# A change to a kernel

A Trainium2 kernel in raw Bass for eight cores. Each change is traced through the code before it is run; then its result is given, and at the end why.

## The inputs

The reference program's inputs, by name, type and shape, before any split over the cores:

~~~text
x: float32 [2, 2048, 512]
ctx_1024: float32 [2, 77, 512]
mask_SxS_ik1: int32 [2048, 2048]
mask_BxS2_ik0: int32 [2, 77]
L0_xattn_q_w: float32 [512, 512]
L0_xattn_q_b: float32 [512]
L0_xattn_k_w: float32 [512, 512]
L0_xattn_k_b: float32 [512]
L0_xattn_v_w: float32 [512, 512]
L0_xattn_v_b: float32 [512]
L0_xattn_o_w: float32 [512, 512]
L0_xattn_o_b: float32 [512]
L0_xattn_cq_w: float32 [512, 512]
L0_xattn_cq_b: float32 [512]
L0_xattn_ck_w: float32 [512, 512]
L0_xattn_ck_b: float32 [512]
L0_xattn_cv_w: float32 [512, 512]
L0_xattn_cv_b: float32 [512]
L0_xattn_co_w: float32 [512, 512]
L0_xattn_co_b: float32 [512]
L0_xattn_lin1_w: float32 [512, 2048]
L0_xattn_lin1_b: float32 [2048]
L0_xattn_lin2_w: float32 [2048, 512]
L0_xattn_lin2_b: float32 [512]
L0_xattn_ln1_g: float32 [512]
L0_xattn_ln1_b: float32 [512]
L0_xattn_ln2_g: float32 [512]
L0_xattn_ln2_b: float32 [512]
L0_xattn_ln3_g: float32 [512]
L0_xattn_ln3_b: float32 [512]
L1_xattn_Wq: float32 [512, 1024]
L1_xattn_bq: float32 [1024]
L1_xattn_Wk: float32 [512, 1024]
L1_xattn_bk: float32 [1024]
L1_xattn_Wv: float32 [512, 1024]
L1_xattn_bv: float32 [1024]
L1_xattn_Wo: float32 [1024, 512]
L1_xattn_bo: float32 [512]
L1_xattn_gamma: float32 [512]
L1_xattn_beta: float32 [512]
~~~

## The kernel

This version passes the check below. Parts that the changes do not touch are left out, as marked.

~~~python
from contextlib import ExitStack
import concourse.bass as bass
from concourse import mybir
F32 = mybir.dt.float32
F32R = mybir.dt.float32r
BF16 = mybir.dt.bfloat16
I32 = mybir.dt.int32
ALU = mybir.AluOpType
ACT = mybir.ActivationFunctionType
AX = mybir.AxisListType
CORES = 8
P = 128
B, S, D = 2, 2048, 512
SHARE = B * S // CORES
PER_BATCH = S // SHARE
T = SHARE // P
KC = D // P
KEYS = 512
NB = S // KEYS
KT = KEYS // P
WT = 3
WIN = WT * P
OPEN = S - WIN
# ... lines 24 to 30 left out
BANK = 512
UNIT = KC * BANK
KB = 1024
REGION_KB = 152
JH = P // HD0
# ... lines 36 to 42 stand in the diff
LAGS = 4, 9, 11, 12, 13, 15, 16
class Banks:
    def __init__(self, psum, ready, read):
        self.psum, self.ready, self.read = psum, ready, read
        self.at, self.fills, self.turn, self.last = {}, [0] * 8, 0, [None] * 8
    def plan(self, names, banks=None, wide=False):
        for i, name in enumerate(names):
            assert name not in self.at
            if banks is None:
                bank, self.turn = self.turn, (self.turn + 1) % 8
            else:
                bank = banks[i]
            taken = (bank, bank + 1) if wide else (bank,)
            earlier = sorted({self.last[b] for b in taken if self.last[b]})
            self.fills[bank] += 1
            self.at[name] = len(self.at), bank, self.fills[bank], earlier
            for b in taken:
                self.last[b] = bank, self.fills[bank]
# ... lines 61 to 75 left out
    def made(self, name):
        return self.at[name][0] + 1
# ... lines 78 to 83 left out
class Ring:
    def __init__(self, raw, halves, loaded, hi_done, split):
        self.raw, self.halves, self.loaded, self.hi_done, self.split = raw, halves, loaded, hi_done, split
        self.units, self.index, self.pieces, self.whole = [], {}, {}, [0, 0]
        self.n_split = 0
    def add(self, name, src, is_split, done, pieces=None):
        u = self.index[name] = len(self.units)
        if pieces:
            self.pieces[name] = pieces
        else:
            self.whole[u % 2] += 1
        self.units.append((src, self.n_split if is_split else None, done, self.whole[u % 2]))
        self.n_split += is_split
# ... lines 97 to 110 stand in the diff
        u = self.index[name]
        if u >= 2:
            _, s, done, _ = self.units[u - 2]
            if s is None:
# ... lines 115 to 117 left out
        sp.dma_start(self.raw[u % 2][:, :, :].rearrange("p c n -> p (c n)"), self.units[u][0]).then_inc(
            self.loaded[u % 2], 16)
    def round(self, eng, name, parts=range(KC), copy=False):
        u = self.index[name]
        s = self.units[u][1]
        if 0 in parts and s >= 2:
            eng.wait_ge(*[x for x in self.units if x[1] == s - 2][0][2])
        for c in parts:
            self.arrived(eng, name, c)
            hi, src = self.halves[s % 2][0][:, c, :], self.raw[u % 2][:, c, :]
            if copy:
                eng.tensor_copy(hi, src).then_inc(self.hi_done[s % 2], 1)
            else:
                eng.activation(hi, src, ACT.Copy).then_inc(self.hi_done[s % 2], 1)
    def rest(self, eng, name, parts=range(KC)):
        u = self.index[name]
        s = self.units[u][1]
        for c in parts:
            eng.wait_ge(self.hi_done[s % 2], self.split_value(s, c))
            eng.tensor_tensor(self.halves[s % 2][1][:, c, :], self.raw[u % 2][:, c, :],
                              self.halves[s % 2][0][:, c, :].bitcast(F32), ALU.subtract).then_inc(
                                  self.split[s % 2], 1)
    def wait_split(self, pe, name, c):
        s = self.units[self.index[name]][1]
        pe.wait_ge(self.split[s % 2], self.split_value(s, c))
    def all_split(self, name):
        s = self.units[self.index[name]][1]
# ... lines 145 to 147 left out
    def of(self, name):
        return self.halves[self.units[self.index[name]][1] % 2]
    def raw_of(self, name):
        return self.raw[self.index[name] % 2]
class Core:
    def __init__(self, nc, ctx, a, out):
# ... lines 154 to 156 left out
        psum = ctx.enter_context(nc.psum_tensor("psum", [P, 8, BANK], F32))
        self.banks = Banks(psum, self.sem("bank_ready"), [self.sem(f"bank{b}_read") for b in range(8)])
    def sem(self, name):
        return self.ctx.enter_context(self.nc.semaphore(name))
# ... lines 161 to 167 left out
    def at(self, name, kb, shape, dt=F32):
        return self.nc.alloc_sbuf_tensor_at(name, shape, dt, offset=self.region + int(kb * KB))
    def halves_at(self, name, kb, shape):
# ... lines 171 to 173 left out
        return [self.at(f"{name}_hi", kb, shape, F32R), self.at(f"{name}_lo", kb + size / KB, shape, F32R)]
def attention_order():
    for t in range(WT):
        for c in range(KC):
            yield "value", (t, c)
            if t == WT - 1 and c > 0:
# ... lines 180 to 190 left out
    yield "near", 11
    for s in range(SLOTS):
        yield "score", s
        j, r = divmod(s, WT * KC)
# ... lines 195 to 201 stand in the diff
                yield "weigh", (j - 1, 2)
                yield "sum", (j - 1, 0)
                yield "sum", (j - 1, 1)
            if r == 7:
# ... lines 206 to 219 left out
def cross_order(blocks, amid, ahead=0):
    pieces = 2 * blocks
    turn, weigh, product, total, norm, flip, flipped = LAGS
    late = ((("flipped", 0), flipped + pieces), *((("weigh", b), weigh + 2 * b) for b in range(blocks)),
            *((("out", p), product + p) for p in range(pieces)), (("sum", 0), total + pieces),
            (("norm", 0), norm + pieces), (("flip", 0), flip + pieces))
    for i in range(-ahead, 4 * T + flipped - 3 + pieces):
# ... lines 227 to 234 left out
class Setup:
    def __init__(self, k):
# ... lines 237 to 241 left out
        self.made = k.sem("constants_made")
        self.columns_in, self.context_in = k.sem("columns_in"), k.sem("context_in")
# ... lines 244 to 252 left out
    def tensor_warm(self, pe):
        pe.wait_ge(self.made, self.MADE)
        for n in range(WARM):
# ... lines 256 to 260 left out
COLUMN, COLUMNS = {}, 0
for _name, _n in (("q", 4), ("k", 4), ("cq", 4), ("ck", 4), ("lin1", 16), ("q1", 8), ("k1", 8)):
    COLUMN[_name] = COLUMNS
    COLUMNS += _n
# ... lines 265 to 273 stand in the diff
        self.mask_in = [k.sem(f"mask{b}_in") for b in range(NB)]
        self.row_in, self.first_in = k.sem("window_row_in"), k.sem("first_row_in")
        self.bias_made = k.sem("window_bias_made")
        self.seen, self.step = k.sem("mask_seen"), k.sem("choice_step")
    def sync_row(self, sp):
        sp.dma_start(self.row[:, :], self.k.a["mask_first"].unsqueeze(0)).then_inc(self.row_in, 16)
    def sync_first(self, sp):
        sp.dma_start(self.first[:, :], self.k.a["mask_first"].partition_broadcast(P)).then_inc(self.first_in, 16)
    def sync_mask(self, sp, b):
        sp.dma_start(self.mask[b][:, :, :].rearrange("p t n -> p (t n)"),
                     self.k.a["mask_blocks"][b * P:(b + 1) * P, :]).then_inc(self.mask_in[b], 16)
# ... lines 285 to 288 left out
    def vector_look(self, dve, b):
        dve.wait_ge(self.mask_in[b], 16)
        part = self.mask[b][:, :, :] if b < NB - 1 else self.mask[b][:, :, 0:KEYS - WIN]
        dve.tensor_reduce(self.least[:, b:b + 1], part, AX.XY, ALU.min, apply_absolute_value=True).then_inc(
            self.seen, 1)
    def vector_window(self, dve):
# ... lines 295 to 307 stand in the diff
                                 ALU.add).then_inc(self.step, 1)
        dve.wait_ge(self.step, 2)
        dve.scalar_tensor_tensor(self.bad[:, 0:1], self.least[:, NB + 1:NB + 2], 0.0, self.bad[:, 1:2],
                                 ALU.not_equal, ALU.add).then_inc(self.step, 1)
    def tensor(self, pe):
        banks = self.k.banks
# ... lines 314 to 319 left out
        banks = self.k.banks
# ... lines 321 to 324 left out
class Projections:
    def __init__(self, k, setup, choice):
        self.k, self.setup, self.choice = k, setup, choice
        self.x_raw = k.at("own_x_t", 84, [P, KC, SHARE])
        self.x = k.halves_at("own_xt", 92, [P, KC, SHARE])
        self.wx_raw = k.at("window_x", 120, [P, KC, WIN])
        self.wx = k.halves_at("window_xt", 108, [P, KC, WIN])
        self.nat = {"q": k.halves_at("query_chunks", 0, [P, KC, SHARE]), "k": k.halves_at("key_chunks", 120, [P, KC, WIN])}
        self.q = k.at("q_stack", 16, [P, JH, KC, SHARE], F32R)
# ... lines 334 to 340 stand in the diff
        self.q_hi, self.k_hi = k.sem("q_hi"), k.sem("k_hi")
        self.v_row_in = k.sem("v_row_in")
        self.rows_one = k.sem("stack_rows_one")
        self.stacks_in = [k.sem(f"stacks{j}_in") for j in range(JH)]
# ... lines 345 to 352 stand in the diff
        sp.dma_start(self.v_row[:, :], self.k.a["v_b"].partition_broadcast(P)).then_inc(self.v_row_in, 16)
    def evicted(self, sp, name):
        banks = self.k.banks
        for o in range(KC):
            sp.wait_ge(banks.read_of(f"{name}{o}"), banks.drained(f"{name}{o}"))
    def stack(self, sp, name, dst, parts, j):
        for part, h in enumerate(parts):
            sp.dma_start(dst[part * HD0:(part + 1) * HD0, j, :, :].bitcast(F32),
                         self.nat[name][h][j * HD0:(j + 1) * HD0, :, :].bitcast(F32)).then_inc(
                             self.stacks_in[j], 16)
    STACKED = 16 * 7
# ... lines 364 to 367 left out
    def sync_bias(self, sp, j):
        sp.wait_ge(self.rows_one, 2 * j + 2)
        sp.wait_ge(self.choice.bias_made, 1)
        sp.dma_start(self.keys[96:97, j, :, :].bitcast(F32),
                     self.choice.bias[:, :].unsqueeze(1).to_broadcast([1, KC, WIN])).then_inc(self.stacks_in[j], 16)
# ... lines 373 to 392 left out
    def tensor_v(self, pe, t, c):
# ... lines 394 to 396 left out
        if t == 0:
            k.ring.wait_split(pe, "v", c)
        last = product(pe, out, [h[:, c, t * P:(t + 1) * P] for h in self.wx], [h[:, c, :] for h in w],
                       c == 0, c == KC - 1)
# ... lines 401 to 408 stand in the diff
        act.wait_ge(k.banks.ready, k.banks.made(f"{name}{o}"))
        col = COLUMN[name] + o
        width = self.WIDTH[name]
# ... lines 412 to 424 left out
    def vector_x(self, dve, c):
        dve.wait_ge(self.x_hi, c + 1)
        dve.tensor_tensor(self.x[1][:, c, :], self.x_raw[:, c, :], self.x[0][:, c, :].bitcast(F32),
# ... lines 428 to 454 left out
class Context:
    def __init__(self, k, setup, name, heads, hd, k_units, v_units, kb, row_kb, raw_kb):
        self.k, self.setup, self.name, self.hd = k, setup, name, hd
        self.raw = {unit: k.at(f"{unit}_raw", kb8, [P, KC, BANK]) for unit, kb8 in raw_kb.items()}
        self.raw_in = {unit: k.sem(f"{unit}_raw_in") for unit in self.raw}
# ... lines 460 to 462 left out
        self.keys = k.at(f"{name}_keys", kb, [P, self.ng, CTX]) if kb else k.keep(f"{name}_keys", [P, self.ng, CTX])
        self.v = (k.at(f"{name}_values", kb + 2.5, [CTX, self.w]) if kb
                  else k.keep(f"{name}_values", [CTX, self.w]))
        self.row = k.at(f"{name}_v_row", row_kb, [CTX, self.w])
        self.row_in = k.sem(f"{name}_v_row_in")
    def sync(self, sp, unit):
        sp.dma_start(self.raw[unit][:, :, :].rearrange("p c n -> p (c n)"), self.k.a["weights"][WEIGHT[unit]]).then_inc(
            self.raw_in[unit], 16)
    def weights(self, pe, unit):
        if unit in self.raw:
            pe.wait_ge(self.raw_in[unit], 16)
            return self.raw[unit]
        self.k.ring.wait_raw(pe, unit)
        return self.k.ring.raw_of(unit)
    def plan_k(self, units=None, banks=None):
        self.k.banks.plan([f"{self.name}_k{u}" for u in units or range(len(self.k_units))], banks)
    def plan_v(self, units=None, banks=None):
        self.k.banks.plan([f"{self.name}_v{u}" for u in units or range(len(self.v_units))], banks)
    def tensor_k(self, pe, units=None):
# ... lines 482 to 496 left out
    def tensor_v(self, pe, units=None):
        for u in units or range(len(self.v_units)):
# ... lines 499 to 508 left out
    def vector_k(self, dve, units=None):
        banks = self.k.banks
        for u in units or range(len(self.k_units)):
# ... lines 512 to 518 left out
    def vector_v(self, dve):
        banks = self.k.banks
        dve.wait_ge(self.row_in, 16)
        for u in range(len(self.v_units)):
            name = f"{self.name}_v{u}"
            dve.wait_ge(banks.ready, banks.made(name))
            dve.tensor_tensor(self.v[:, u * BANK:(u + 1) * BANK], banks.bank(name)[0:CTX, :],
                              self.row[:, u * BANK:(u + 1) * BANK], ALU.add).then_inc(banks.read_of(name), 1)
class Attention:
    SCALE = float(HD0) ** -0.5
    def __init__(self, k, setup, proj, choice, context):
        self.k, self.setup, self.proj, self.choice, self.context = k, setup, proj, choice, context
        self.weights = [k.at(f"weights{c}", 84 + 8 * c, [P, KC, SHARE]) for c in range(WT)]
        self.both = k.at("weights_added", 108, [P, KC, SHARE])
        self.av, self.sums, self.spread = (
            k.at(n, kb, [P, SHARE]) for n, kb in (("weighed", 78), ("sum_rows", 80), ("inverse_spread", 82)))
        self.quotient = k.at("att_quotient", 116, [P, SHARE])
# ... lines 536 to 538 left out
        self.rows_in = [k.sem(f"most_rows{j}_in") for j in range(JH)]
        self.added, self.weighed = k.sem("weights_added"), k.sem("weighed")
        self.repeated = k.sem("inverse_repeated")
        self.hi_done, self.split = k.sem("att_hi"), k.sem("att_split")
        self.out = proj.nat["q"]
        banks = k.banks
        for what, n in attention_order():
            if what == "value" and n[1] == KC - 1:
                banks.plan([f"v{n[0]}"], [4 + n[0]])
            elif what == "key" and n == KC - 1:
                context.plan_k((0,), [7])
            elif what == "context_value" and n == KC - 1:
                context.plan_v((0,), [4])
# ... lines 552 to 558 stand in the diff
                banks.plan([f"av{n[0]}"], [6])
            elif what == "sum" and n[1] == (1 if n[0] < JH - 1 else WT - 1):
                banks.plan([f"sum{n[0]}"], [7 if n[0] < JH - 1 else 3])
            elif what == "turn":
                banks.plan([f"t{n}"], [7])
            elif what == "spread":
                banks.plan([f"i{n}"], [7])
                if n == JH - 1:
                    banks.read_twice(f"i{n}")
            elif what == "verdict":
                banks.plan(["verdict"], [0])
    def tensor(self, pe):
        banks, proj, ident = self.k.banks, self.proj, self.setup.ident
        for what, n in attention_order():
# ... lines 573 to 578 left out
            elif what == "near":
                j, r = divmod(n, KC * T // 2)
                if r == 0:
                    pe.wait_ge(proj.stacks_in[j], proj.STACKED)
# ... lines 583 to 585 left out
                for i in range(2):
                    o, qt = divmod(2 * r + i, T)
                    last = pe.matmul(out[:, i, 0:WIN], proj.q[0:BIASED_ROWS, j, o, qt * P:(qt + 1) * P],
# ... lines 589 to 597 left out
            elif what == "score":
                j, kt, o = n // (WT * KC), n // KC % WT, n % KC
                if kt == 0 and o == 0:
                    pe.wait_ge(self.rows_in[j], 16)
# ... lines 602 to 604 left out
            elif what == "weigh":
                j, kt = n
                out = banks.claim(pe, f"av{j}") if kt == 0 else banks.bank(f"av{j}")
                if j == 0 and kt == 0:
                    for t in range(WT):
                        pe.wait_ge(banks.read_of(f"v{t}"), banks.drained(f"v{t}"))
                self.wait_exp(pe, (j * WT + kt + 1) * KC - 1)
                for o in range(KC):
                    h = o * JH + j
                    last = pe.matmul(out[o * HD0:(o + 1) * HD0, :], proj.v[:, kt, h * HD0:(h + 1) * HD0],
                                     self.weights[kt][:, o, :], start=kt == 0, stop=kt == WT - 1)
                last.then_inc(*((self.weighed, 1) if kt < WT - 1 else (banks.ready, 1)))
            elif what == "sum":
# ... lines 618 to 620 left out
                if ends:
                    src = self.weights[part]
                    self.wait_exp(pe, (j * WT + part + 1) * KC - 1)
# ... lines 624 to 626 left out
                else:
                    src = self.weights[WT - 1]
                stop = part == (WT - 1 if ends else 1)
# ... lines 630 to 646 left out
            elif what == "verdict":
                self.choice.tensor(pe)
    def exp(self, act, n):
        banks = self.k.banks
        j, kt, o = n // (WT * KC), n // KC % WT, n % KC
        act.wait_ge(banks.ready, banks.made(f"s{n}"))
        if j > 0 and o == 0:
            if kt < WT - 1:
                act.wait_ge(self.weighed, (j - 1) * (WT - 1) + kt + 1)
# ... lines 656 to 660 left out
    def wait_exp(self, eng, n):
        for name in (f"s{n}", f"s{n - 1}"):
            eng.wait_ge(self.k.banks.read_of(name), self.k.banks.drained(name))
    def scalar_rows(self, act, j):
        banks = self.k.banks
        act.wait_ge(banks.ready, banks.made(f"m{j}"))
        if j >= 2:
            act.wait_ge(self.rows_in[j - 2], 16)
        act.activation(self.most_row[j % 2][:, :], banks.bank(f"m{j}")[0:KC * T, 0:P], ACT.Copy).then_inc(
            banks.read_of(f"m{j}"), 1)
    def scalar_send(self, act, j):
        banks = self.k.banks
        act.wait_ge(self.proj.rows_one, 2 * j + 2)
        act.wait_ge(banks.read_of(f"m{j}"), banks.drained(f"m{j}"))
        act.dma_start(self.proj.q[97:98, j, :, :].bitcast(F32).rearrange("a o n -> a (o n)"),
                      self.most_row[j % 2][:, :].bitcast(F32)).then_inc(self.rows_in[j], 16)
    def scalar_av(self, act, j):
        banks = self.k.banks
        act.wait_ge(banks.ready, banks.made(f"av{j}"))
        if j > 0:
            act.wait_ge(banks.read_of(f"i{j - 1}"), banks.drained(f"i{j - 1}"))
        act.activation(self.av[:, :], banks.bank(f"av{j}"), ACT.Copy).then_inc(banks.read_of(f"av{j}"), 1)
# ... lines 683 to 688 stand in the diff
        if j == 0:
            for i in range(JH):
                act.wait_ge(self.proj.stacks_in[i], self.proj.STACKED)
        if j < JH - 1:
# ... lines 693 to 695 left out
        for half in range(2):
            cols = slice(half * SHARE // 2, (half + 1) * SHARE // 2)
            act.wait_ge(banks.read_of(f"i{j}"), banks.drained(f"i{j}") + half)
            act.activation(self.out[0][:, j, cols], self.quotient[:, cols], ACT.Copy).then_inc(self.hi_done, 1)
    def vector_near(self, dve, n):
        banks = self.k.banks
        j, r = divmod(n, KC * T // 2)
        dve.wait_ge(banks.ready, banks.made(f"n{n}"))
        dve.tensor_reduce(self.most[j][:, 2 * r:2 * r + 2], banks.pair(f"n{n}")[:, :, 0:WIN], AX.X, ALU.max,
                          negate=True).then_inc(banks.read_of(f"n{n}"), 1)
    def vector_invert(self, dve, j):
        banks = self.k.banks
# ... lines 708 to 713 left out
    def vector_divide(self, dve, j):
        banks = self.k.banks
# ... lines 716 to 723 left out
        for half in range(2):
            cols = slice(half * SHARE // 2, (half + 1) * SHARE // 2)
            dve.tensor_tensor(self.quotient[:, cols], self.av[:, cols], banks.bank(f"i{j}")[:, cols],
                              ALU.mult).then_inc(banks.read_of(f"i{j}"), 1)
    def lo_last(self, dve):
        j = JH - 1
        for half in range(2):
            cols = slice(half * SHARE // 2, (half + 1) * SHARE // 2)
# ... lines 732 to 734 left out
    def lo(self, eng, j):
        eng.wait_ge(self.hi_done, j + 1)
        eng.tensor_tensor(self.out[1][:, j, :], self.quotient[:, :], self.out[0][:, j, :].bitcast(F32),
                          ALU.subtract).then_inc(self.split, 1)
    def gpsimd_add(self, pool, j, o):
        banks = self.k.banks
        self.wait_exp(pool, (j * WT + 1) * KC + o)
# ... lines 742 to 745 left out
class AllKeys:
    SCALE = Attention.SCALE
    def __init__(self, k, setup, proj):
        self.k, self.setup, self.out = k, setup, proj.nat["q"]
        self.keys, self.v = k.at("all_keys", 30, [P, KC, S]), k.at("all_values", 62, [P, S // P, D])
        self.q, self.w, self.x = (k.at(f"all_{n}", kb, [P, KC, BANK]) for n, kb in (("q", 94), ("w", 102), ("x", 110)))
        self.weights, self.mask = k.at("all_weights", 118, [P, S]), k.at("all_mask", 126, [P, NB, KEYS], I32)
        self.weights_t = k.at("all_weights_t", 134, [P, S // P, P])
        self.bias, self.v_row = k.at("all_mask_bias", 142, [P, S], BF16), k.at("all_v_row", 146, [P, D])
        self.lows, self.low, self.sum, self.inverse = (
            k.at(f"all_{n}", 148 + i / 16, [P, w])
            for i, (n, w) in enumerate((("lows", NB), ("low", 1), ("sum", 1), ("inverse", 1))))
        self.banks = Banks(k.banks.psum, k.sem("all_ready"), [k.sem(f"all_bank{b}_read") for b in range(8)])
        self.jobs = [("q", 0)] + [("k", b) for b in range(NB)] + [("v", b) for b in range(NB)]
        self.units = [(qt, o, j) for qt in range(T) for o in range(KC) for j in range(JH)]
# ... lines 761 to 764 left out
        self.w_in, self.x_in, self.row_in, self.mask_in = (k.sem(f"all_{n}_in") for n in ("w", "x", "v_row", "mask"))
        self.biased, self.lowest, self.exped, self.inverted, self.normed, self.hi_done = (
            k.sem(f"all_{n}") for n in ("mask_bias_made", "lowest", "exp_done", "inverted", "normed", "hi_done"))
    def sync(self, sp):
        banks, a = self.banks, self.k.a
        sp.dma_start(self.v_row[:, :], a["v_b"].partition_broadcast(P)).then_inc(self.row_in, 16)
        for n, (name, b) in enumerate(self.jobs):
# ... lines 772 to 777 left out
            sp.dma_start(self.x[:, :, :].rearrange("p c n -> p (c n)"), src).then_inc(self.x_in, 16)
        for t in range(T):
            if t > 0:
                sp.wait_ge(self.biased, t)
            sp.dma_start(self.mask[:, :, :], a["mask_blocks"].rearrange("(b p) n -> p b n", p=P)[
                :, :, t * KEYS:(t + 1) * KEYS]).then_inc(self.mask_in, 16)
    def tensor(self, pe):
        banks, ident = self.banks, self.setup.ident
        for n, (name, b) in enumerate(self.jobs):
            pe.wait_ge(self.w_in, 16 * ("qkv".index(name) + 1))
            pe.wait_ge(self.x_in, 16 * (n + 1))
# ... lines 789 to 798 left out
        for n, (qt, o, j) in enumerate(self.units):
            rows = slice(j * HD0, (j + 1) * HD0)
            for b in range(NB):
                pe.matmul(banks.claim(pe, f"s{n}_{b}"), self.q[rows, o, qt * P:(qt + 1) * P],
                          self.keys[rows, o, b * KEYS:(b + 1) * KEYS], start=True, stop=True).then_inc(
# ... lines 804 to 820 left out
        banks = self.banks
# ... lines 822 to 830 left out
        banks = self.banks
# ... lines 832 to 874 left out
class Tail:
    def __init__(self, k, setup, name, stream, rows, xt):
# ... lines 877 to 879 left out
        self.rows_in = k.sem(f"{name}_rows_in")
        self.biased, self.stats_done, self.var_done = (
            k.sem(f"{name}_{n}") for n in ("residual_biased", "stats_done", "variance_done"))
        self.rstd_steps, self.gained, self.normed = (
            k.sem(f"{name}_{n}") for n in ("rstd_steps", "gained", "normed"))
        self.hi_done = k.sem(f"{name}_xt_hi")
# ... lines 886 to 893 left out
    def sync_rows(self, sp):
        for row, src in zip(self.rows, ("bias", "gain", "shift")):
            sp.dma_start(row[:, :], self.k.a[f"{self.name}_{src}"].partition_broadcast(P)).then_inc(self.rows_in, 16)
    def pool_bias(self, pool, t, before=None):
        pool.wait_ge(self.rows_in, 48)
# ... lines 899 to 905 left out
        banks, x = self.k.banks, self.x[:, t, :]
# ... lines 907 to 930 left out
        banks = self.k.banks
# ... lines 932 to 937 left out
        banks = self.k.banks
# ... lines 939 to 942 left out
        banks = self.k.banks
# ... lines 944 to 955 left out
        banks = self.k.banks
        for t in tiles:
            pe.wait_ge(banks.read_of(self.xn(t)), banks.drained(self.xn(t)))
class Join:
    def __init__(self, k, att, tail):
        self.k, self.att, self.tail = k, att, tail
        tail.plan_ends()
    def tensor(self, pe):
        k, tail = self.k, self.tail
        w = k.ring.of("o")
        pe.wait_ge(self.att.split, JH + 1)
# ... lines 967 to 977 left out
class Cross:
    def __init__(self, k, setup, name, heads, hd, context, before, tail, q_units, o_units, q_kb, at, kd_kb, sc_kb,
                 pt_kb, small_kb, mask_kb=None, amid=None, filler=None):
        self.k, self.setup, self.name, self.hd, self.context = k, setup, name, hd, context
        self.before, self.tail, self.q_units, self.o_units, self.masked = before, tail, q_units, o_units, mask_kb is not None
# ... lines 983 to 988 left out
        self.att = at
# ... lines 990 to 995 left out
        self.zeroed, self.kd_hi, self.kd_split = (k.sem(f"{name}_kd_{n}") for n in ("zeroed", "hi", "split"))
        self.q_hi, self.maxed, self.negated, self.inverted, self.weighted, self.att_hi = (
            k.sem(f"{name}_{n}") for n in ("q_hi", "maxed", "negated", "inverted", "weighted", "att_hi"))
        if self.masked:
# ... lines 1000 to 1002 left out
            self.mask_in, self.mask_made = k.sem("context_mask_in"), k.sem("mask_row_made")
    def plan(self):
        banks = self.k.banks
        for o in range(self.ng):
            if o == 2:
                banks.plan([self.before.xn(T - 1)])
            banks.plan([f"{self.name}_q{o}_0"])
        for what, n in self.order():
            if what == "score":
                banks.plan([f"{self.name}_s{n}"], (n % 3,))
            elif what == "turn":
                banks.plan([f"{self.name}_p{n}"], (3 + n % 2,))
            elif what == "query":
                banks.plan([f"{self.name}_q{n}_1"], (5 + n % 3,))
            elif what == "key":
                self.filler.plan_k((n,), (6 + n,))
            elif what == "weigh":
                banks.plan([f"{self.name}_o{n[0]}{n[1]}"], (5,))
            elif what == "out" and n[1] == 2 * self.gb - 1:
                banks.plan([self.tail.y(n[0])], (6 + n[0] % 2,))
            elif what == "flip" and self.filler:
                t = n[0]
                if t == T - 2:
                    self.filler.plan_v((0, 1), (3, 4))
                if t < T - 1:
                    banks.plan([self.tail.xn(t)], (t,))
# ... lines 1029 to 1037 left out
        banks = self.k.banks
# ... lines 1039 to 1075 left out
    def tensor(self, pe):
        k, banks, name = self.k, self.k.banks, self.name
# ... lines 1078 to 1081 left out
        for what, n in self.order():
# ... lines 1083 to 1130 left out
            elif what == "out":
                t, piece = n
# ... lines 1133 to 1144 left out
        banks, name = self.k.banks, f"{self.name}_q{o}_{half}"
# ... lines 1146 to 1151 left out
        banks, name = self.k.banks, f"{self.name}_q{o}_{half}"
# ... lines 1153 to 1159 left out
        banks, name = self.k.banks, self.name
# ... lines 1161 to 1189 left out
    def vector(self, dve, between):
        banks, name = self.k.banks, self.name
# ... lines 1192 to 1194 left out
        for what, n in self.order(VECTOR_AHEAD):
# ... lines 1196 to 1218 left out
            elif what == "weigh":
# ... lines 1220 to 1222 left out
                dve.tensor_tensor(self.att[1][:, b * KC:(b + 1) * KC, cols], banks.bank(
                    f"{name}_o{t}{b}").rearrange("p (c q) -> p c q", q=P),
                    self.att[0][:, b * KC:(b + 1) * KC, cols].bitcast(F32), ALU.subtract).then_inc(
# ... lines 1226 to 1250 left out
class Feed:
    RING = 3
    def __init__(self, k, setup, before, tail):
        self.k, self.setup, self.before, self.tail = k, setup, before, tail
        self.h = k.halves_at("hidden", 62, [P, NF, SHARE])
        self.raw = k.at("hidden_raw", 126, [P, self.RING, SHARE])
        self.hi_done, self.split, self.used = k.sem("hidden_hi"), k.sem("hidden_split"), k.sem("lin2_used")
# ... lines 1258 to 1298 left out
    def scalar(self, act, f):
        banks = self.k.banks
        for o in range(f * KC, (f + 1) * KC):
# ... lines 1302 to 1306 left out
            act.activation(self.raw[:, o % self.RING, :], banks.bank(f"h{o}"), ACT.Relu, bias=bias).then_inc(
                banks.read_of(f"h{o}"), 1)
    def gpsimd(self, pool, between):
        banks = self.k.banks
        for o in range(NF):
# ... lines 1312 to 1314 left out
            pool.tensor_tensor(self.h[1][:, o, :], self.raw[:, o % self.RING, :], self.h[0][:, o, :].bitcast(F32),
                               ALU.subtract).then_inc(self.split, 1)
def build(nc, a, out):
    with ExitStack() as ctx:
        k = Core(nc, ctx, a, out)
        ready = k.banks.ready
        raw = [k.keep(f"weights_raw{s}", [P, KC, BANK]) for s in range(2)]
        halves = [[k.keep(f"weights_{h}{s}", [P, KC, BANK], F32R) for h in ("hi", "lo")] for s in range(2)]
        k.ring = Ring(raw, halves, *([k.sem(f"unit_{n}{s}") for s in range(2)] for n in ("loaded", "hi", "split")))
# ... lines 1324 to 1328 left out
        k.stream = k.at("stream", 16, [P, T, D])
        rows0, rows1 = ([k.at(f"rows{s}_{n}", kb + 2 * i, [P, D]) for i, n in enumerate(("bias", "gain", "shift"))]
                        for s, kb in enumerate((24, 37)))
        xt = k.halves_at("x_t", 46, [P, KC, SHARE])
# ... lines 1333 to 1335 left out
        banks = k.banks
        choice = Choice(k, setup)
        proj = Projections(k, setup, choice)
        att = Attention(k, setup, proj, choice, c0)
        everywhere = AllKeys(k, setup, proj)
        tail1 = Tail(k, setup, "ln1", k.stream, rows0, xt)
        join = Join(k, att, tail1)
        tail2 = Tail(k, setup, "ln2", k.stream, rows1, xt)
        cross = Cross(k, setup, "cross", H0, HD0, c0, tail1, tail2, ["cq"], ["co"], 62, att.out, 78, 88, 98, 114,
                      amid={1: (("key", 0),), 2: (("keyed", 0), ("key", 1)), 3: (("keyed", 1),),
                            **{4 + o: (("query", o),) for o in range(4)}}, filler=c1)
        cross.plan()
        tail3 = Tail(k, setup, "ln3", k.stream, rows0, xt)
        feed = Feed(k, setup, tail2, tail3)
        tail4 = Tail(k, setup, "ln4", k.stream, rows1, None)
        second = Cross(k, setup, "second", H1, HD1, c1, tail3, tail4, ["q1_0", "q1_1"], ["o1_0", "o1_1"], 62,
                       k.halves_at("second_att", 94, [P, 8, SHARE]), 132, 142, 0, 126, 43,
                       amid={o: (("query", o),) for o in range(8)})
        second.plan()
# ... lines 1355 to 1358 left out
        for name, split, done in (
                ("q", 1, until("q3")), ("k", 1, until("k3")), ("v", 1, until(f"v{WT - 1}")), ("o", 1, until(tail1.y(last_tile))), ("cq", 1, until("cross_q3_1")),
                ("k1_0", 0, until("c1_k0")), ("k1_1", 0, until("c1_k1")), ("co", 1, until(tail2.y(last_tile))),
                ("lin1_0", 1, until("h3")),
                *((f"lin1_{f}", 1, until(f"h{4 * f + 3}")) for f in range(1, 4)),
# ... lines 1364 to 1370 stand in the diff
        stored = k.sem("stored")
# ... lines 1372 to 1383 stand in the diff
                ring.load(sp, "v")
                c0.sync(sp, "ck")
                proj.evicted(sp, "q")
                for j in range(2):
                    proj.sync_q(sp, j)
                proj.evicted(sp, "k")
                proj.sync_k(sp, 0)
                proj.sync_bias(sp, 0)
                c0.sync(sp, "cv")
# ... lines 1393 to 1418 stand in the diff
            def _(pe):
                setup.tensor_warm(pe)
                proj.tensor_q(pe)
                proj.tensor_k(pe)
                att.tensor(pe)
            @block.scalar
            def _(act):
# ... lines 1426 to 1432 left out
                proj.scalar_k(act)
                att.scalar_rows(act, 0)
                att.scalar_send(act, 0)
# ... lines 1436 to 1446 stand in the diff
                        att.scalar_sums(act, j - 1)
                        att.scalar_av(act, j - 1)
                    if j > 1 and r == 1:
                        att.scalar_hi(act, j - 2)
                att.scalar_hi(act, JH - 2)
                att.scalar_sums(act, JH - 1)
                att.scalar_av(act, JH - 1)
                att.scalar_hi(act, JH - 1)
            @block.vector
            def _(dve):
                for c in range(KC):
                    proj.vector_x(dve, c)
                    ring.rest(dve, "q", (c,))
                proj.vector_wx(dve)
                ring.rest(dve, "k")
                choice.vector_bias(dve)
                proj.vector_q(dve)
                ring.rest(dve, "v")
# ... lines 1465 to 1467 left out
                for n in range(EARLY):
                    att.vector_near(dve, n)
# ... lines 1470 to 1475 left out
                for s in range(SLOTS):
                    j, r = divmod(s, WT * KC)
                    pair = EARLY + s // 3 * 2 + s % 3
                    if s % 3 < 2 and pair < PAIRS:
                        att.vector_near(dve, pair)
                    if j > 0:
                        if r == 8:
# ... lines 1483 to 1493 stand in the diff
                att.vector_divide(dve, JH - 1)
                att.lo_last(dve)
            @block.gpsimd
            def _(pool):
                setup.gpsimd(pool)
                for j in range(JH):
                    proj.gpsimd_rows(pool, j)
# ... lines 1501 to 1511 stand in the diff
                att.lo(pool, JH - 2)
        other = nc.values_load(choice.other[:, :], min_val=0, max_val=1)
        with nc.If(other):
# ... lines 1515 to 1527 left out
        with nc.Else():
            with nc.Block() as block:
                @block.gpsimd
                def _(pool):
                    pool.wait_ge(att.split, JH + 1)
        with nc.Block() as block:
            @block.sync
            def _(sp):
# ... lines 1536 to 1554 left out
                for t in range(T):
                    sp.wait_ge(tail4.normed, t + 1)
                    sp.dma_start(out[t * P:(t + 1) * P, :], k.stream[:, t, :]).then_inc(stored, 16)
# ... lines 1558 to 1656 left out
def kernel(**inputs):
# ... lines 1658 to 1664 left out
    units = []
# ... lines 1666 to 1682 left out
    shared.update(v_b=first["v_b"], cv_b=first["cv_b"], v1_b=second["bv"])
# ... lines 1684 to 1690 left out
    mask, context_mask = np.asarray(inputs["mask_SxS_ik1"]), np.asarray(inputs["mask_BxS2_ik0"])
    in_maps = []
    for core in range(CORES):
# ... lines 1694 to 1712 left out
~~~

## The check

Each version is built for the chip and then run in the instruction-level simulator with its race detector on. The run must end, and the outputs must be finite and agree with the reference within bounds. A version can fail by a data race, a semaphore race, a deadlock, NaN or inf, wrong values, a read of memory that it has not written, or a refusal by the build. The simulator fills memory that was never written with NaN and refuses most reads of bytes that still belong to an earlier tile. The race detector takes semaphore waits and drains, with what follows from them, as order. Queue order serves between TensorE's matmuls and transposes, except in the row-tile case below; on another engine it does not order a compute instruction's write after an earlier compute instruction's read, whatever the distance. It also counts as data races, when nothing orders them, two engines on one PSUM bank and 32-partition quadrant, reads included; two matmuls from different row tiles of one tiling mode into one bank and quadrant; and two Pool instructions in which different Q7 cores both read or both write the same 16 partitions, the cores being counted from each operand's start partition. A wait on an engine's compute instruction covers its earlier compute instructions. Most reads of SBUF or PSUM bytes last written under another tensor's name are refused, padding included.

## Change 1, to the kernel above

~~~diff
--- before.py
+++ after.py
@@ -36,7 +36,7 @@
 SLOTS = JH * WT * KC
 PAIRS = JH * KC * T // 2
 EARLY = 12
-WARM = 12
+WARM = 20
 ROWS, BIASED_ROWS = 98, 97
 VECTOR_AHEAD, SCALAR_AHEAD = 1, 0
 LAST_MOVES = 8
@@ -97,14 +97,17 @@
     def arrived(self, eng, name, c):
         u = self.index[name]
         if name in self.pieces:
-            if c % 2 == 0:
+            if len(self.pieces[name]) == KC:
+                eng.wait_ge(self.pieces[name][c], 16)
+            elif c % 2 == 0:
                 eng.wait_ge(self.pieces[name][c // 2], 16)
         elif c == 0:
             eng.wait_ge(self.loaded[u % 2], 16 * self.units[u][3])
-    def load_piece(self, sp, name, c):
-        u = self.index[name]
-        sp.dma_start(self.raw[u % 2][:, c:c + 2, :].rearrange("p c n -> p (c n)"),
-                     self.units[u][0][:, c * BANK:(c + 2) * BANK]).then_inc(self.pieces[name][c // 2], 16)
+    def load_piece(self, sp, name, piece):
+        u, n = self.index[name], KC // len(self.pieces[name])
+        c = piece * n
+        sp.dma_start(self.raw[u % 2][:, c:c + n, :].rearrange("p c n -> p (c n)"),
+                     self.units[u][0][:, c * BANK:(c + n) * BANK]).then_inc(self.pieces[name][piece], 16)
     def split_value(self, s, c):
         return 4 * (s // 2) + c + 1
     def load(self, sp, name):
@@ -195,7 +198,7 @@
         pair = EARLY + s // 3 * 2 + s % 3
         if s % 3 < 2 and pair < PAIRS:
             yield "near", pair
-        if r == 5 and j < JH - 1:
+        if r == 7 and j < JH - 1:
             yield "rows", j + 1
         if j > 0:
             if r == 3:
@@ -265,9 +268,9 @@
 class Choice:
     def __init__(self, k, setup):
         self.k, self.setup = k, setup
-        self.mask = [k.at(f"mask{b}", kb, [P, T, KEYS], I32) for b, kb in enumerate((120, 132, 140, 132))]
+        self.mask = [k.at(f"mask{b}", kb, [P, T, KEYS], I32) for b, kb in enumerate((132, 140, 120, 120))]
         self.first = k.at("first_row", 128, [P, WIN], I32)
-        self.differs = k.at("mask_differs", 120, [P, T, WIN])
+        self.differs = k.at("mask_differs", 16, [P, T, WIN])
         self.row, self.bias = k.at("window_row", 78, [1, WIN], I32), k.at("window_bias", 80, [1, WIN])
         self.least, self.bad = k.keep("least_mask", [P, NB + 2]), k.keep("bad", [P, 2])
         self.other = k.keep("other_mask", [1, 1], I32)
@@ -295,13 +298,14 @@
         dve.wait_ge(self.first_in, 16)
         dve.tensor_reduce(self.least[:, NB + 1:NB + 2], self.first[:, :], AX.X, ALU.min,
                           apply_absolute_value=True).then_inc(self.seen, 1)
-        dve.wait_ge(self.seen, 1)
         dve.tensor_tensor(self.differs[:, :, :], self.mask[NB - 1][:, :, KEYS - WIN:KEYS],
                           self.first[:, :].unsqueeze(1).to_broadcast([P, T, WIN]), ALU.not_equal).then_inc(self.seen, 1)
-        dve.wait_ge(self.seen, NB + 2)
+    COMPARED, WINDOW_SEEN, SEEN = 3, 4, NB + 3
+    def vector_differs(self, dve):
+        dve.wait_ge(self.seen, self.COMPARED)
         dve.tensor_reduce(self.least[:, NB:NB + 1], self.differs[:, :, :], AX.XY, ALU.max).then_inc(self.seen, 1)
     def vector_decide(self, dve):
-        dve.wait_ge(self.seen, NB + 3)
+        dve.wait_ge(self.seen, self.SEEN)
         dve.tensor_reduce(self.bad[:, 0:1], self.least[:, 0:NB], AX.X, ALU.min).then_inc(self.step, 1)
         dve.wait_ge(self.step, 1)
         dve.scalar_tensor_tensor(self.bad[:, 1:2], self.bad[:, 0:1], 0.0, self.least[:, NB:NB + 1], ALU.is_equal,
@@ -334,7 +338,7 @@
         self.keys = k.at("k_stack", 48, [P, JH, KC, WIN], F32R)
         self.v = k.at("v", 72, [P, WT, D])
         self.v_row = k.at("v_bias_row", 148, [P, D])
-        self.x_in = [k.sem(f"own_x{c}_in") for c in range(2)]
+        self.x_in = [k.sem(f"own_x{c}_in") for c in range(KC)]
         self.wx_in = k.sem("window_x_in")
         self.x_hi, self.x_split = k.sem("own_x_hi"), k.sem("own_x_split")
         self.wx_hi, self.wx_split = k.sem("window_x_hi"), k.sem("window_x_split")
@@ -345,8 +349,7 @@
         k.banks.plan([f"q{o}" for o in range(KC)] + [f"k{o}" for o in range(KC)])
     WIDTH = {"q": SHARE, "k": WIN}
     def sync_x(self, sp, c):
-        sp.dma_start(self.x_raw[:, c:c + 2, :].rearrange("p c n -> p (c n)"),
-                     self.k.a["x_t"][:, c * SHARE:(c + 2) * SHARE]).then_inc(self.x_in[c // 2], 16)
+        sp.dma_start(self.x_raw[:, c, :], self.k.a["x_t"][:, c * SHARE:(c + 1) * SHARE]).then_inc(self.x_in[c], 16)
     def sync_wx(self, sp):
         sp.dma_start(self.wx_raw[:, :, :].rearrange("p c n -> p (c n)"), self.k.a["x_window"]).then_inc(self.wx_in, 16)
     def sync_v_row(self, sp):
@@ -401,8 +404,7 @@
         if c == KC - 1:
             last.then_inc(k.banks.ready, 1)
     def scalar_x(self, act, c):
-        if c % 2 == 0:
-            act.wait_ge(self.x_in[c // 2], 16)
+        act.wait_ge(self.x_in[c], 16)
         act.activation(self.x[0][:, c, :], self.x_raw[:, c, :], ACT.Copy).then_inc(self.x_hi, 1)
     def scalar_chunk(self, act, name, hi_done, o):
         k = self.k
@@ -552,7 +554,7 @@
             elif what == "near":
                 banks.plan([f"n{n}"], [n % 2 * 2], wide=True)
             elif what == "rows":
-                banks.plan([f"m{n}"], [0])
+                banks.plan([f"m{n}"], [6])
             elif what == "score":
                 banks.plan([f"s{n}"], [4 + (n + 1) % 2])
             elif what == "weigh" and n[1] == WT - 1:
@@ -683,6 +685,8 @@
     def scalar_sums(self, act, j):
         banks = self.k.banks
         act.wait_ge(banks.ready, banks.made(f"sum{j}"))
+        if j == 0:
+            act.wait_ge(self.proj.stacks_in[JH - 1], self.proj.STACKED)
         act.activation(self.sums[:, :], banks.bank(f"sum{j}"), ACT.Copy).then_inc(banks.read_of(f"sum{j}"), 1)
     def scalar_hi(self, act, j):
         banks = self.k.banks
@@ -1364,7 +1368,7 @@
                 *((f"lin2_{f}", 1, (feed.used, f + 1) if f < 3 else until(tail3.y(last_tile))) for f in range(4)),
                 ("q1_0", 1, until("second_q3_1")), ("q1_1", 1, until("second_q7_1")),
                 ("o1_0", 1, until(tail4.y(last_tile))), ("o1_1", 1, until(tail4.y(last_tile)))):
-            pieces = [k.sem(f"{name}_piece{c}_in") for c in range(2)] if name in ("q", "k") else None
+            pieces = [k.sem(f"{name}_piece{c}_in") for c in range({"q": KC, "k": 2}[name])] if name in ("q", "k") else None
             k.ring.add(name, a["weights"][WEIGHT[name]], split, done, pieces)
         ring = k.ring
         stream_in = k.sem("stream_in")
@@ -1372,12 +1376,12 @@
         with nc.Block() as block:
             @block.sync
             def _(sp):
-                for c in (0, 2):
+                for c in range(KC):
                     proj.sync_x(sp, c)
                     ring.load_piece(sp, "q", c)
                 proj.sync_wx(sp)
-                for c in (0, 2):
-                    ring.load_piece(sp, "k", c)
+                for piece in range(2):
+                    ring.load_piece(sp, "k", piece)
                 setup.sync(sp)
                 choice.sync_row(sp)
                 proj.sync_v_row(sp)
@@ -1393,26 +1397,28 @@
                 sp.dma_start(c0.row[:, :], a["cv_b"].partition_broadcast(CTX)).then_inc(c0.row_in, 16)
                 proj.sync_k(sp, 1)
                 proj.sync_bias(sp, 1)
-                sp.wait_ge(att.rows_in[0], 16)
+                proj.sync_bias(sp, 2)
+                proj.sync_bias(sp, 3)
                 for j in range(2, JH):
+                    if j == JH - 1:
+                        sp.wait_ge(att.rows_in[0], 16)
                     proj.sync_q(sp, j)
                     proj.sync_k(sp, j)
-                    proj.sync_bias(sp, j)
                 ring.load(sp, "o")
                 ring.load(sp, "cq")
                 for j in range(JH):
                     sp.wait_ge(proj.stacks_in[j], proj.STACKED)
+                choice.sync_mask(sp, 3)
+                choice.sync_first(sp)
                 sp.wait_ge(ready, banks.made("s0"))
                 choice.sync_mask(sp, 0)
-                choice.sync_first(sp)
                 choice.sync_mask(sp, 1)
-                choice.sync_mask(sp, 2)
-                sp.wait_ge(ready, banks.made(f"s{WT * KC - 1}"))
-                sp.dma_start(k.stream[:, :, :], a["x"].rearrange("(t p) n -> p t n", p=P)).then_inc(stream_in, 16)
                 sp.wait_ge(ready, banks.made(f"s{2 * WT * KC - 1}"))
                 tail1.sync_rows(sp)
-                sp.wait_ge(choice.seen, 2)
-                choice.sync_mask(sp, 3)
+                sp.wait_ge(choice.seen, Choice.COMPARED)
+                choice.sync_mask(sp, 2)
+                sp.wait_ge(choice.seen, Choice.WINDOW_SEEN)
+                sp.dma_start(k.stream[:, :, :], a["x"].rearrange("(t p) n -> p t n", p=P)).then_inc(stream_in, 16)
                 ring.load(sp, "k1_0")
                 ring.load(sp, "k1_1")
             @block.tensor
@@ -1436,11 +1442,11 @@
                 for s in range(SLOTS):
                     j, r = divmod(s, WT * KC)
                     att.exp(act, s)
-                    if j == 0 and r % 3 == 1:
+                    if j == 2 and r % 3 == 0:
                         ring.round(act, "o", (r // 3,))
-                    if j == 1 and r % 3 == 1:
+                    if j == 3 and r % 3 == 0:
                         ring.round(act, "cq", (r // 3,))
-                    if r == 5 and j < JH - 1:
+                    if r == 7 and j < JH - 1:
                         att.scalar_rows(act, j + 1)
                         att.scalar_send(act, j + 1)
                     if j > 0 and r == 5:
@@ -1483,11 +1489,14 @@
                             att.vector_invert(dve, j - 1)
                         if r == 11:
                             att.vector_divide(dve, j - 1)
-                    if s in (28, 29, 36, 38):
-                        choice.vector_look(dve, (28, 29, 36, 38).index(s))
-                    if s == 39:
+                    if s == 28:
+                        choice.vector_look(dve, NB - 1)
                         choice.vector_window(dve)
-                    if s == 40:
+                    if s == 33:
+                        choice.vector_differs(dve)
+                    if s in (36, 37, 40):
+                        choice.vector_look(dve, (36, 37, 40).index(s))
+                    if s == 41:
                         choice.vector_decide(dve)
                 choice.vector_other(dve)
                 att.vector_invert(dve, JH - 1)
@@ -1501,11 +1510,10 @@
                 for j in range(JH - 1):
                     for o in range(KC):
                         att.gpsimd_add(pool, j, o)
-                    if j == 0:
-                        ring.rest(pool, "o")
-                    else:
+                    if j > 0:
                         att.lo(pool, j - 1)
-                        ring.rest(pool, "cq", range(2 * j - 2, 2 * j))
+                ring.rest(pool, "o")
+                ring.rest(pool, "cq")
                 pool.wait_ge(stream_in, 16)
                 for t in range(T):
                     tail1.pool_bias(pool, t)
~~~

### Trace

1. The hunks in order:
 - `WARM` goes from 12 to 20.
 - `arrived`/`load_piece` take one sem per chunk when there are KC pieces.
 - Row order: "rows" j+1 moves from r=5 to r=7.
 - Choice: the masks sit at KB 132, 140, 120, 120, and `differs` at 16.
 - `vector_window` loses two waits, and `vector_differs` is split off.
 - `x_in` has four sems, one DMA per chunk.
 - `m{n}` moves from PSUM bank 0 to 6.
 - `scalar_sums(0)` gains a wait on `stacks_in[3]`.
 - `q` gets four piece sems.
 - SP order: biases 2 and 3 go early, the `rows_in[0]` wait moves to j=3, mask 3 and first load before s0, and masks 2 and stream wait on `seen`.
 - ACT rounds "o"/"cq" in j=2 and j=3.
 - The DVE choice slots and Pool's `rest` calls move.

2. Chunk loads. KC=4. For q, n = 4//4 = 1, so pieces 0, 1, 2, 3 write raw[0][:, c:c+1, :] from columns c·512 to (c+1)·512 and increment `pieces[c]`. `arrived` waits `pieces[c]` for every c. For k, n = 2: pieces 0 and 1 cover chunks 0–1 and 2–3, and the even-c wait indexes c//2 = 0, 1. DVE's `rest` reads raw behind `hi_done`, so it inherits the wait. `x_raw[:, c, :]` is [128, 512] on both sides, and `scalar_x(c)` waits `x_in[c]` at 16. Nothing is left unloaded.

3. WARM. The matmul lines are left out. More of them stay on TensorE, where matmuls complete in order; the printed lines show no count that depends on 12.

4. Does `differs` at 16 overwrite live data? Size: 4·384·4 = 6144 bytes, 16 to 22. `q_stack` j=0 takes 4·512·4 = 8 KiB, 16 to 24. Its readers are near 0–7 and scores 0–11. At s=28 DVE first runs `vector_near` with pair 12+9·2+1 = 31, which waits `ready` for n31, issued after s11. The DMA writers of q j=0 precede PE's waits on `stacks_in[0]` and `rows_in[0]`. The write is therefore ordered after every user of these bytes.

5. The count on `seen`:
 - s=28: look(3) gives 1, the first reduction 2, the comparison 3.
 - s=33: waits 3 (COMPARED), reads `differs`, gives 4.
 - s=36, 37, 40: looks 0, 1, 2 give 5, 6, 7.
 - s=41: decide waits NB+3 = 7.

 All increments come from DVE, so each value names one prefix. Columns 3, 5, 4, 0, 1, 2 of `least` are all written before decide. The dropped `wait_ge(seen, 1)` guarded the overlap of `differs` with mask 0 at 120; that overlap is gone. The comparison needs only mask 3 and first, both waited.

6. Mask placement. Mask 3 takes 120–128 and first 128–129.5. The older tenant is `key_chunks`, 120–132, and `wx_raw` before it. SP waits all four `stacks_in` at 112 before these loads, so the stack DMAs have read the chunks. Could the dropped `made("s0")` wait matter here? The printed tenants of 120–132 need only the stacks; the context raw addresses are left out. Masks 0 and 1 at 132 and 140 keep the s0 wait, the same guard those bytes had. Mask 2 at 120 waits seen ≥ 3, after both reads of mask 3. Look(2) at s=40 waits `mask_in[2]`. Ordered.

7. Stream. [128, 4, 512] is 8 KiB at 16–24, over `differs`. The DMA waits seen ≥ 4, when the read of `differs` is complete; step 4 orders the q readers before that. Pool waits `stream_in` before the bias. `sync_rows` at 24–30 still waits s23, past the last user of q j=1.

8. Bias early. `window_bias` at 80 is read by the DMAs of j=2 and 3; `sum_rows` at 80 is written by `scalar_sums(0)` at s=17. Near 16 (s=6) makes PE wait `stacks_in[2]`, covered by `ready` at sum0. Near 24 falls at s=18, too late for j=3; the new wait on `stacks_in[3]` at STACKED closes it. Can that wait hang? SP needs rows_one=8, which Pool provides from its start in the printed order, and `rows_in[0]`, which ACT sends before its loop. Neither needs s=17. Each stack sem still receives seven DMAs, and waiters want the full 112, so the order of the bias among them does not matter.

9. Bank 6 for `m`. v2 is in bank 6 as well, then m0, m1, av0, m2. A claim waits for the previous reader.
 - m2 at s=19: PE issues weigh(0,2) at s=15, ACT evicts av0 after exp 17, and m2 follows. This fits.
 - Last: m3 at s=31 after av1, evicted at s=29.

 Could weigh(j,0) fall before r=7? `av` is planned at weigh(j,2), after `m{j+1}`, so an earlier claim would wait for a later transpose and hang. Lines 206 to 219 are left out. The printed structure has weigh(j-1,2) at r=3 and av eviction at r=5, with rows moved to 7 behind them; whether weigh(j,0) follows r=7 stays unseen.

 For m0, the claim waits v2's reader. Its DVE position is left out. Near 0–11 start on DVE after `rest("v")`, with three hidden lines between; a hang would need v2's eviction behind a near that PE issues after m0.

10. Are the row maxima ready? m1 needs near 8–15, the last at s=4; m2 needs 23 at s=16; m3 needs 31 at s=28. All precede r=7. The send for j+1 precedes s=12(j+1), and both PE and ACT use r=7.

11. Rounds. "o" rounds run at s=24, 27, 30, 33 with parts 0–3; "cq" at 36, 39, 42, 45. Split index 3 waits k3 and index 4 waits v2, both long done. Their halves are rewritten only after PE's reads. Pool runs `rest` after lo(1), waiting `hi_done` 5–8 and 9–12 on their parities. SP's `k1_0` load waits the "o" split and `k1_1` the "cq" split, both last in its list.

12. Is there a cycle through Pool? lo(2) follows `rest("cq")` and `stream_in`. The round at s=45 needs exp 45, not lo(2). `stream_in` needs DVE s=33. The lo(2) waiter among printed lines is the final divide, after the loop. lo(1) precedes the moved rests, so the divide at s=47 is not held by them. No cycle is found.

13. Forecast. The riskiest printed new access is the write of `differs` over q j=0, closed by the `ready` wait for n31; the stream over it is closed by WINDOW_SEEN. What remains is the bank 6 claim order, which rests on unseen slots of weigh and v; a misfit there would be a deadlock. The printed lines support a pass.

Verdict before the run: it passes the check (chance of passing: 79 in 100).

### Result

The version passed the check. It also gave the right result on a Trainium2 chip.

## Why change 1 passed

A near version failed with a data race:

~~~text
RaceCondition: Single-core race (core 0)
WRITE(sum_rows_125) without proper synchronization with prior op READ(window_bias_102) that updates stacks3_in to 112, but this WRITE only waited on stacks3_in >= 0. The prior op is SDMA packets on HWDGE queue of SP (qSPDynamicHW) engines 0,1,2,3 (#46 on engine 0).
Prior Instruction I-248 :  SP DMACopy wait:S[window_bias_made]>=1 out=[dt.float32@k_stack_117_set+594432:[[6144, 1], [384, 4], [1, 384]]] in=[dt.float32@window_bias_102_set:[[384, 1], [0, 4], [1, 384]]] queue=qSPDynamicHW mode=Copy oob_is_err=True cce_op=AluOpType.bypass single_packet=False ant_dge_precooked=False  update:S[stacks3_in]+=16
[cut]
~~~

From that version to this one:

~~~diff
--- before.py
+++ after.py
@@ -686,4 +686,6 @@
         banks = self.k.banks
         act.wait_ge(banks.ready, banks.made(f"sum{j}"))
+        if j == 0:
+            act.wait_ge(self.proj.stacks_in[JH - 1], self.proj.STACKED)
         act.activation(self.sums[:, :], banks.bank(f"sum{j}"), ACT.Copy).then_inc(banks.read_of(f"sum{j}"), 1)
     def scalar_hi(self, act, j):
@@ -1396,4 +1398,6 @@
                 proj.sync_k(sp, 1)
                 proj.sync_bias(sp, 1)
+                proj.sync_bias(sp, 2)
+                proj.sync_bias(sp, 3)
                 for j in range(2, JH):
                     if j == JH - 1:
@@ -1401,5 +1405,4 @@
                     proj.sync_q(sp, j)
                     proj.sync_k(sp, j)
-                    proj.sync_bias(sp, j)
                 ring.load(sp, "o")
                 ring.load(sp, "cq")
@@ -1508,9 +1511,8 @@
                     for o in range(KC):
                         att.gpsimd_add(pool, j, o)
-                    if j == 0:
-                        ring.rest(pool, "o")
-                    else:
+                    if j > 0:
                         att.lo(pool, j - 1)
-                        ring.rest(pool, "cq", range(2 * j - 2, 2 * j))
+                ring.rest(pool, "o")
+                ring.rest(pool, "cq")
                 pool.wait_ge(stream_in, 16)
                 for t in range(T):
~~~

The place most easily broken is the row `window_bias` at KB 80. SP issues the stack DMAs of j=3 last of the four, behind its wait on `att.rows_in[0]`. That wait is not a new delay for them: it stood before j=2 in the old code and now stands before j=3. What the change does take away before s=17 is ScalarE's rounds of "o", moved from j=0 to j=2, and its first rounds of "cq" (s=13 and 16), moved to j=3; they waited for loads that SP issues after those DMAs, and this is likely what ordered the write before. `sum_rows` has the same address: `("sum_rows", 80)` against `k.at("window_bias", 80, [1, WIN])`. ScalarE writes it in `scalar_sums(0)`, at s=17.

PE's wait on `stacks_in[3]` comes only with near 24, at s=18, and so does not stand behind `sum0`. In this version `act.wait_ge(self.proj.stacks_in[JH - 1], self.proj.STACKED)` orders the write after all seven DMAs on that semaphore, the bias DMA among them. SP issues `sync_bias(sp, 2)` before that of 3, and near 16 at s=6 has already made PE wait for `stacks_in[2]`.

The near version lacks that wait and issues `proj.sync_bias(sp, j)` last in each j. The Pool lines that also differ, the moved `ring.rest` calls, do not touch this pair. Its message names exactly this pair: the write of `sum_rows_125` against the read of `window_bias_102` by I-248, which brings `stacks3_in` to 112, with "only waited on stacks3_in >= 0". The rule, that an engine's write needs a semaphore wait behind the read of the same bytes by a DMA on SP's queue, comes from the check and the message; for the order of two DMAs the DMA page likewise leaves only the completion semaphore.

The trace in hindsight. Step 8 decided it: it found the shared KB 80, saw that near 24 at s=18 is too late, and closed it with the new wait. The near version's message confirms that hazard.

Step 12 is right that "the divide at s=47 is not held by them". The divide of head 2 comes at s = 3·12+11 = 47, and the printed order on Pool is lo(0), lo(1), `rest("o")`, `rest("cq")`, lo(2), with lo(1) after the twelve adds; that divide would need only lo(1). Step 12 is inexact where it calls the final divide the lo(2) waiter among the printed lines: the waits of `vector_divide` are left out, and the printed waits on `att.split` at JH + 1 are those of `Join.tensor` and of Pool in the Else arm. All of these come after the loop, so no cycle follows.

Steps 3, 6, 9 and 11 leaned partly on left-out lines. The pass settles the doubt of step 9 about bank 6 claims.

To carry over. When DMAs that read a small buffer are delayed or reordered, look up every tensor at the same address and check that its first writer waits for the last of those reads, not for an earlier head's.
